# A change to a kernel

A Trainium2 kernel in raw Bass for eight cores. Each change is traced through the code before it is run; then its result is given, and at the end why.

## The inputs

From the reference program:

~~~python
kernel_name = 'mk_recurrent_d1_jaxref_4096_8803b8'
def setup_inputs(seed: int = 0):
    np.random.seed(seed)
    _w = jnp.asarray
    def _L0_attn_setup():
        import jax, jax.numpy as jnp
        import numpy as np
        EMBED = 4096
        H = 32
        KV = 8
        D = EMBED // H
        REP = H // KV
        def _rope(t, cos, sin):
            t = t.reshape(*t.shape[:-1], 2, D // 2)
            t1, t2 = (t[..., 0, :], t[..., 1, :])
            return jnp.concatenate([t1 * cos - t2 * sin, t1 * sin + t2 * cos], axis=-1)
        key = jax.random.key(seed)
        ks = jax.random.split(key, 7)
        B, S = (1, 2048)
        x = jax.random.normal(ks[0], (B, S, EMBED), dtype=jnp.float32)
        wq = jax.random.normal(ks[1], (EMBED, EMBED), dtype=jnp.float32) * 0.02
        bq = jax.random.normal(ks[2], (EMBED,), dtype=jnp.float32) * 0.02
        wk = jax.random.normal(ks[3], (EMBED, KV * D), dtype=jnp.float32) * 0.02
        bk = jax.random.normal(ks[4], (KV * D,), dtype=jnp.float32) * 0.02
        wv = jax.random.normal(ks[5], (EMBED, KV * D), dtype=jnp.float32) * 0.02
        bv = jax.random.normal(ks[6], (KV * D,), dtype=jnp.float32) * 0.02
        return {'x': x, 'wq': wq, 'bq': bq, 'wk': wk, 'bk': bk, 'wv': wv, 'bv': bv}
    _L0_attn_in = _L0_attn_setup()
    def _L0_ffn_setup():
        import jax, jax.numpy as jnp
        import numpy as np
        def sparsemax(z):
            E = z.shape[-1]
            z_sorted = -jnp.sort(-z, axis=-1)
            z_cum = jnp.cumsum(z_sorted, axis=-1)
            k = jnp.arange(1, E + 1, dtype=z.dtype)
            support = 1.0 + k * z_sorted > z_cum
            k_z = jnp.sum(support, axis=-1, keepdims=True)
            tau_sum = jnp.take_along_axis(z_cum, k_z.astype(jnp.int32) - 1, axis=-1)
            tau = (tau_sum - 1.0) / k_z.astype(z.dtype)
            return jnp.maximum(z - tau, 0.0)
        key = jax.random.key(seed)
        ks = jax.random.split(key, 6)
        B, S, D_IN, D_OUT, E, R = (8, 2048, 4096, 4096, 8, 16)
        x = jax.random.normal(ks[0], (B, S, D_IN), dtype=jnp.float32)
        W_base = jax.random.normal(ks[1], (D_OUT, D_IN), dtype=jnp.float32) * D_IN ** (-0.5)
        b_base = jax.random.normal(ks[2], (D_OUT,), dtype=jnp.float32) * 0.01
        W_router = jax.random.normal(ks[3], (E, D_IN), dtype=jnp.float32) * D_IN ** (-0.5)
        b_router = jnp.zeros((E,), dtype=jnp.float32)
        lora_A = jax.random.normal(ks[4], (E, D_IN, R), dtype=jnp.float32) * D_IN ** (-0.5)
        lora_B = jnp.zeros((E, R, D_OUT), dtype=jnp.float32)
        return {'x': x, 'W_base': W_base, 'b_base': b_base, 'W_router': W_router, 'b_router': b_router, 'lora_A': lora_A, 'lora_B': lora_B}
    _L0_ffn_in = _L0_ffn_setup()
    _d = {
        "L0_attn_x": _L0_attn_in["x"],
        "L0_attn_wq": _L0_attn_in["wq"],
        "L0_attn_bq": _L0_attn_in["bq"],
        "L0_attn_wk": _L0_attn_in["wk"],
        "L0_attn_bk": _L0_attn_in["bk"],
        "L0_attn_wv": _L0_attn_in["wv"],
        "L0_attn_bv": _L0_attn_in["bv"],
        "L0_ffn_W_base": _L0_ffn_in["W_base"],
        "L0_ffn_b_base": _L0_ffn_in["b_base"],
        "L0_ffn_W_router": _L0_ffn_in["W_router"],
        "L0_ffn_b_router": _L0_ffn_in["b_router"],
        "L0_ffn_lora_A": _L0_ffn_in["lora_A"],
        "L0_ffn_lora_B": _L0_ffn_in["lora_B"],
    }
    _x0 = _d["L0_attn_x"]
    _d["L0_attn_x"] = jax.random.normal(jax.random.fold_in(jax.random.key(seed), 1), (4, 2048, 4096), dtype=_x0.dtype)
    del _x0
    return _d
~~~

## The kernel

This version passes the check below.

~~~python
import numpy as np
from contextlib import ExitStack
import concourse.bass as bass
import concourse.mybir as mybir
from concourse.bass_utils import run_bass_kernel_spmd
F32 = mybir.dt.float32
BF16 = mybir.dt.bfloat16
AF = mybir.ActivationFunctionType
ALU = mybir.AluOpType
AX = mybir.AxisListType.X
DM = 4096
SEQ = 2048
NH = 16
NKV = 4
NT = 16
RSC = 0.08838834764831843
GUARD = (1.02 * RSC) ** 2
PRO = 64
FILLS = [("K", 0, b) for b in range(4)] + [("Q", 0, b) for b in range(4)]
for _h in range(NH):
    FILLS += [("G", _h, b) for b in range(4)]
    if _h % 4 == 1 and _h // 4 < 3:
        FILLS += [("K", _h // 4 + 1, b) for b in range(4)]
    if _h < NH - 1:
        FILLS += [("Q", _h + 1, b) for b in range(4)]
NMM = {"K": 32, "Q": 32, "G": 33}
COST = {"K": 1, "Q": 1, "G": 1}
def plan():
    steps = [[] for _ in range(PRO + 64 * NH)]
    done = [0] * len(FILLS)
    def spread(which, at):
        total = sum(NMM[FILLS[f][0]] * COST[FILLS[f][0]] for f in which)
        spent, k, j = 0, 0, 0
        for i, st in enumerate(at):
            while k < len(which) and spent * len(at) < total * (i + 1):
                f = which[k]
                kind = FILLS[f][0]
                need = (total * (i + 1) - spent * len(at) + COST[kind] * len(at) - 1) // (COST[kind] * len(at))
                n = min(NMM[kind] - j, max(1, need))
                steps[st].append((f, j, j + n))
                spent += n * COST[kind]
                j += n
                if j == NMM[kind]:
                    done[f] = st
                    k, j = k + 1, 0
    spread(list(range(8)), list(range(PRO)))
    f0 = 8
    for h in range(NH):
        n = 4 + (4 if h % 4 == 1 and h // 4 < 3 else 0) + (4 if h < NH - 1 else 0)
        base = PRO + 64 * h
        if h < NH - 1:
            spread(list(range(f0, f0 + n)), list(range(base, base + 64)))
        else:
            for b in range(4):
                spread([f0 + b], list(range(base + (0, 10, 24, 38)[b], base + (10, 24, 38, 52)[b])))
        f0 += n
    return steps, done
STEPS, DONE = plan()
ROPES = [f for f in range(len(FILLS)) if FILLS[f][0] != "G"]
GATES = [f for f in range(len(FILLS)) if FILLS[f][0] == "G"]
ROPE_OF = {f: i for i, f in enumerate(ROPES)}
GATE_OF = {(FILLS[f][1], FILLS[f][2]): i for i, f in enumerate(GATES)}
ROPE_Q = {(FILLS[f][1], FILLS[f][2]): i for i, f in enumerate(ROPES) if FILLS[f][0] == "Q"}
def at_step(fills, later, first=0):
    out = {}
    for i, f in enumerate(fills):
        out.setdefault(DONE[f] + later + (first if DONE[f] < PRO else 0), []).append(i)
    return out
ROPE_EV, ROPE_DO, ROPE_SQ = at_step(ROPES, 1), at_step(ROPES, 2), at_step(ROPES, 5)
ROPE_PT, ROPE_NM, ROPE_MX = at_step(ROPES, 6), at_step(ROPES, 8, 4), at_step(ROPES, 9, 4)
GATE_U, GATE_T, GATE_Y = at_step(GATES, 1), at_step(GATES, 3), at_step(GATES, 4)
LAST = PRO + 64 * NH + 10
BLOCKS = [FILLS[f][:2] for f in range(0, len(FILLS), 4)]
NB = len(BLOCKS)
BLOCK_AT = {}
for _w in range(2, NB):
    BLOCK_AT.setdefault(DONE[4 * (_w - 2) + 3] + 1, []).append(_w)
def av_steps(n):
    i = n % 16
    if n == 64 * NH:
        return [n - 3, n - 2, n - 1]
    if i == 0:
        return [n - 3, n - 2, n - 1] if n else []
    return [n - 3] if i >= 3 else []
def build_nc():
    nc = bass.Bass("TRN2", target_bir_lowering=False)
    xb = nc.dram_tensor("xb", [SEQ, DM], F32, kind="ExternalInput").ap()
    xr = nc.dram_tensor("xr", [64, 128, 512], F32, kind="ExternalInput").ap()
    wvp = nc.dram_tensor("wvp", [128, 32 * 512], F32, kind="ExternalInput").ap()
    law = nc.dram_tensor("law", [128, 32 * 136], F32, kind="ExternalInput").ap()
    wblk = nc.dram_tensor("wblk", [NB, 128, 33 * 128], F32, kind="ExternalInput").ap()
    bq2 = nc.dram_tensor("bq2", [128, NH], F32, kind="ExternalInput").ap()
    bk2 = nc.dram_tensor("bk2", [128, NKV], F32, kind="ExternalInput").ap()
    bb2 = nc.dram_tensor("bb2", [128, NH], F32, kind="ExternalInput").ap()
    bvr = nc.dram_tensor("bvr", [1, 512], F32, kind="ExternalInput").ap()
    brr = nc.dram_tensor("brr", [1, 8], F32, kind="ExternalInput").ap()
    cosf = nc.dram_tensor("cosf", [128, SEQ], F32, kind="ExternalInput").ap()
    ssin = nc.dram_tensor("ssin", [128, SEQ], F32, kind="ExternalInput").ap()
    i128 = nc.dram_tensor("i128", [128, 128], F32, kind="ExternalInput").ap()
    m32 = nc.dram_tensor("m32", [128, 128], F32, kind="ExternalInput").ap()
    out = nc.dram_tensor("out", [64, 128, 512], F32, kind="ExternalOutput").ap()
    es = ExitStack()
    SB = lambda n, sh, d: es.enter_context(nc.sbuf_tensor(n, sh, d))
    with es:
        xnt = SB("xnt", [128, 4 * 32 * 512], BF16)
        vt = SB("vt", [128, 16 * 4 * 130], BF16)
        ar = SB("ar", [128, 32000], BF16)
        c_id = SB("c_id", [128, 128], BF16)
        c_m32 = SB("c_m32", [128, 128], BF16)
        c_bq = SB("c_bq", [128, NH], F32)
        c_bk = SB("c_bk", [128, NKV], F32)
        c_bb = SB("c_bb", [128, NH], F32)
        c_br = SB("c_br", [128, 8], F32)
        c_eps = SB("c_eps", [128, 1], F32)
        c_scr = SB("c_scr", [128, 1], F32)
        kmx = SB("kmx", [128, 4], F32)
        part = SB("part", [128, 32], BF16)
        nmx = SB("nmx", [128, 2], F32)
        kmax2 = SB("kmax2", [128, 2], F32)
        qmx = SB("qmx", [128, 8], F32)
        bnd2 = SB("bnd2", [128, 8], F32)
        c_half = SB("c_half", [128, 1], F32)
        root = SB("root", [128, 8], F32)
        cneg = SB("cneg", [128, 8], F32)
        rz = SB("rz", [128, 4], F32)
        bank = [es.enter_context(nc.psum_tensor(f"pb{i}", [128, 512], F32)) for i in range(8)]
        xn4 = xnt[:].rearrange("p (tb fc c) -> p tb fc c", tb=4, c=512)
        vt4 = vt[:].rearrange("p (t k c) -> p t k c", t=16, c=130)
        def b16(o, n):
            return ar[:, o // 2:o // 2 + n]
        def f32(o, n):
            return ar[:, o // 2:o // 2 + 2 * n].bitcast(F32)
        wslot = [b16(0, 4224), b16(8448, 4224)]
        c_cos, c_sin = b16(16896, 2048), b16(20992, 2048)
        qch = [b16(25088 + 1024 * i, 512) for i in range(5)]
        qraw, qsw = b16(30208, 512), b16(31232, 512)
        exps = [b16(32256 + 1024 * i, 512) for i in range(4)]
        ych = [b16(36352 + 1024 * i, 512) for i in range(4)]
        turned, wide, wideT = b16(44544, 512), f32(45568, 32), f32(45696, 32)
        ubuf, tbuf, prod = f32(40448, 512), f32(42496, 512), f32(44544, 512)
        xo = [f32(46592, 512), f32(48640, 512)]
        yfeat = b16(50688, 512)
        hwT = b16(51712, 2048)
        kt = [b16(55808, 2048), b16(59904, 2048)]
        wv4 = b16(0, 16384).rearrange("p (k fc c) -> p k fc c", k=4, c=128)
        xs = [b16(32768, 4096), b16(40960, 4096), b16(51712, 4096)]
        bvrow = f32(49152, 512)
        law3 = b16(32768, 4352).rearrange("p (fc c) -> p fc c", c=136)
        bst = f32(60416, 48)
        mv = f32(60608, 2)
        sdv, rsd, nmr = f32(60616, 1), f32(60620, 1), f32(60624, 1)
        htok = b16(59904, 2048)
        zl, rv, mf = f32(41984, 128), f32(42496, 128), f32(43008, 128)
        tau, sr, cnt, rc = f32(43520, 16), f32(43584, 16), f32(43648, 16), f32(43712, 16)
        z3, rv3, mf3 = (a.rearrange("p (t c) -> p t c", c=8) for a in (zl, rv, mf))
        sem = lambda n: es.enter_context(nc.semaphore(n))
        s_cst, s_id, s_m32, s_law, s_cs = sem("s_cst"), sem("s_id"), sem("s_m32"), sem("s_law"), sem("s_cs")
        s_x = [sem("s_x0"), sem("s_x1"), sem("s_x2")]
        s_wv = [sem(f"s_wv{i}") for i in range(4)]
        s_w = [sem("s_w0"), sem("s_w1")]
        s_xl = [sem("s_xl0"), sem("s_xl1")]
        s_out = [sem("s_out0"), sem("s_out1")]
        s_yt = sem("s_yt")
        s_tr, s_v, s_lg, s_fill, s_s, s_av = sem("s_tr"), sem("s_v"), sem("s_lg"), sem("s_fill"), sem("s_s"), sem("s_av")
        s_prt = sem("s_prt")
        s_nrm, s_htr = sem("s_nrm"), sem("s_htr")
        s_fev = [sem("s_fev0"), sem("s_fev1")]
        s_sd, s_tev, s_exp, s_sq, s_t, s_hwT = sem("s_sd"), sem("s_tev"), sem("s_exp"), sem("s_sq"), sem("s_t"), sem("s_hwT")
        s_ini, s_var, s_xn, s_vadd, s_lev, s_hw = sem("s_ini"), sem("s_var"), sem("s_xn"), sem("s_vadd"), sem("s_lev"), sem("s_hw")
        s_rope, s_nmax, s_bq, s_y, s_avf, s_res = sem("s_rope"), sem("s_nmax"), sem("s_bq"), sem("s_y"), sem("s_avf"), sem("s_res")
        s_root, s_bnd = sem("s_root"), sem("s_bnd")
        block = es.enter_context(nc.Block())
        @block.gpsimd
        def _(e):
            def x_load(t):
                e.dma_start(out=xs[t % 3], in_=xb[128 * t:128 * t + 128, :]).then_inc(s_x[t % 3], 16)
            def wv_load(k):
                e.dma_start(out=wv4[:, k, :, :].rearrange("p fc c -> p (fc c)"),
                            in_=wvp[:, 4096 * k:4096 * k + 4096]).then_inc(s_wv[k], 16)
            x_load(0)
            e.dma_start(out=c_id[:], in_=i128).then_inc(s_id, 16)
            e.dma_start(out=c_m32[:], in_=m32).then_inc(s_m32, 16)
            x_load(1)
            wv_load(0)
            x_load(2)
            wv_load(1)
            for t in range(3, NT):
                e.wait_ge(s_tr, 4 * (t - 2))
                x_load(t)
                if t < 5:
                    wv_load(t - 1)
            e.wait_ge(s_tr, 4 * NT)
            e.dma_start(out=law3.rearrange("p fc c -> p (fc c)"), in_=law).then_inc(s_law, 16)
            e.wait_ge(s_v, NT)
            e.dma_start(out=wslot[0], in_=wblk[0]).then_inc(s_w[0], 16)
            e.dma_start(out=c_cos, in_=cosf).then_inc(s_cs, 16)
            e.dma_start(out=c_sin, in_=ssin).then_inc(s_cs, 16)
            e.dma_start(out=wslot[1], in_=wblk[1]).then_inc(s_w[1], 16)
            for st in range(LAST):
                for r in ROPE_MX.get(st, ()):
                    kind, h, b = FILLS[ROPES[r]]
                    if kind == "Q":
                        u = 4 * h + b
                        e.wait_ge(s_bq, u + 1)
                        e.tensor_tensor(root[:, u % 8:u % 8 + 1], bnd2[:, u % 8:u % 8 + 1], c_half[:],
                                        ALU.pow).then_inc(s_root, 1)
                        e.wait_ge(s_root, u + 1)
                        e.tensor_scalar(cneg[:, u % 8:u % 8 + 1], root[:, u % 8:u % 8 + 1], -1.0, None,
                                        ALU.mult).then_inc(s_bnd, 1)
                for w in BLOCK_AT.get(st, ()):
                    e.wait_ge(s_fill, 4 * (w - 2) + 4)
                    e.dma_start(out=wslot[w % 2], in_=wblk[w]).then_inc(s_w[w % 2], 16)
        @block.sync
        def _(e):
            e.dma_start(out=c_bq[:], in_=bq2).then_inc(s_cst, 16)
            e.dma_start(out=c_bk[:], in_=bk2).then_inc(s_cst, 16)
            e.dma_start(out=c_bb[:], in_=bb2).then_inc(s_cst, 16)
            e.dma_start(out=c_br[:], in_=brr.partition_broadcast(128)).then_inc(s_cst, 16)
            e.dma_start(out=bvrow, in_=bvr.partition_broadcast(128)).then_inc(s_cst, 16)
            e.wait_ge(s_vadd, NT)
            for u in range(2):
                e.dma_start(out=xo[u], in_=xr[u]).then_inc(s_xl[u], 16)
            for st in range(LAST):
                n = st - PRO
                for g in GATE_Y.get(st, ()):
                    e.wait_ge(s_y, g + 1)
                    if g >= 1:
                        e.wait_ge(s_yt, 16 * g)
                    if g >= 4:
                        e.wait_ge(s_avf, g - 3)
                    e.dma_start_transpose(out=ych[g % 4].rearrange("p (t c) -> p t c", c=128), in_=yfeat).then_inc(s_yt, 16)
                if n % 16 == 1 and 1 < n <= 64 * NH + 1:
                    u = n // 16 - 1
                    e.wait_ge(s_res, u + 1)
                    e.dma_start(out=out[u], in_=xo[u % 2]).then_inc(s_out[u % 2], 16)
                    if u + 2 < 64:
                        e.wait_ge(s_out[u % 2], 16 * (u // 2 + 1))
                        e.dma_start(out=xo[u % 2], in_=xr[u + 2]).then_inc(s_xl[u % 2], 16)
            e.wait_ge(s_out[0], 16 * 32)
            e.wait_ge(s_out[1], 16 * 32)
        @block.vector
        def _(e):
            e.memset(vt4[:, :, :, 128:130], 2.0)
            e.memset(c_half[:], 0.5)
            e.memset(c_eps[:], 1e-5).then_inc(s_ini, 1)
            def vadd(t):
                e.wait_ge(s_v, t + 1)
                if t == 0:
                    e.wait_ge(s_cst, 80)
                e.tensor_tensor(vt4[:, t, :, 0:128], bank[4 + t % 4][:].rearrange("p (k c) -> p k c", c=128),
                                bvrow.rearrange("p (k c) -> p k c", c=128), ALU.add).then_inc(s_vadd, 1)
            for t in range(NT):
                x = xs[t % 3]
                e.wait_ge(s_x[t % 3], 16 * (t // 3 + 1))
                for i in range(8):
                    e.bn_stats(bst[:, 6 * i:6 * i + 6], x[:, 512 * i:512 * i + 512])
                e.drain()
                e.bn_aggr(mv, bst).then_inc(s_var, 1)
                e.wait_ge(s_sd, t + 1)
                e.reciprocal(rsd, sdv)
                e.drain()
                e.tensor_scalar(nmr, mv[:, 0:1], rsd, -1.0, ALU.mult, ALU.mult)
                e.drain()
                e.tensor_scalar(x, x, rsd, nmr, ALU.mult, ALU.add).then_inc(s_xn, 1)
                if t == 4:
                    vadd(0)
                if t == 5:
                    vadd(1)
                    vadd(2)
                if t >= 5:
                    vadd(t - 2)
            vadd(NT - 2)
            vadd(NT - 1)
            for t in range(NT):
                e.wait_ge(s_lg, t + 1)
                e.tensor_tensor(z3[:, t, :], bank[t % 2][:, 128:136], c_br[:], ALU.add)
                e.tensor_copy(htok[:, 128 * t:128 * t + 128], bank[t % 2][:, 0:128]).then_inc(s_lev, 1)
            tau_b = tau.unsqueeze(2).to_broadcast([128, 16, 8])
            def sparse_first():
                e.drain()
                e.reduce_sum(tau, z3, axis=AX)
                e.drain()
                e.tensor_scalar(tau, tau, -1.0, 0.125, ALU.add, ALU.mult)
            def sparse_turn():
                e.drain()
                e.tensor_tensor(rv3, z3, tau_b, ALU.subtract)
                e.drain()
                e.tensor_scalar(rv, rv, 0.0, None, ALU.max)
                e.drain()
                e.tensor_scalar(mf, rv, 1e30, 1.0, ALU.mult, ALU.min)
                e.reduce_sum(sr, rv3, axis=AX)
                e.drain()
                e.reduce_sum(cnt, mf3, axis=AX)
                e.drain()
                e.reciprocal(rc, cnt)
                e.drain()
                e.scalar_tensor_tensor(out=sr, in0=sr, scalar=-1.0, in1=rc, op0=ALU.add, op1=ALU.mult)
                e.drain()
                e.tensor_tensor(tau, tau, sr, ALU.add)
            def sparse_end():
                e.drain()
                e.tensor_tensor(rv3, z3, tau_b, ALU.subtract)
                e.drain()
                e.tensor_scalar(rv, rv, 0.0, None, ALU.max)
                e.drain()
                h3 = htok.rearrange("p (g c) -> p g c", c=16)
                e.tensor_tensor(h3, h3, rv.unsqueeze(2).to_broadcast([128, 128, 16]), ALU.mult).then_inc(s_hw, 1)
            def finish(u):
                h, b = u // 4, u % 4
                e.wait_ge(s_av, 16 * (u + 1))
                e.wait_ge(s_yt, 16 * (GATE_OF[(h, b)] + 1))
                e.wait_ge(s_xl[u % 2], 16 * (u // 2 + 1))
                for k in range(2):
                    zc = bank[3 + k][:].rearrange("p (i c) -> p i c", c=256)[:, :, 128]
                    e.reciprocal(rz[:, 2 * k:2 * k + 2], zc)
                e.drain()
                if u >= 1:
                    e.wait_ge(s_res, u)
                for i in range(4):
                    mm = e.scalar_tensor_tensor(out=prod[:, 128 * i:128 * i + 128],
                                                in0=bank[3 + i // 2][:, 256 * (i % 2):256 * (i % 2) + 128],
                                                scalar=rz[:, i:i + 1], in1=ych[b][:, 128 * i:128 * i + 128],
                                                op0=ALU.mult, op1=ALU.mult)
                mm.then_inc(s_avf, 1)
                e.drain()
                e.tensor_tensor(xo[u % 2], prod, xo[u % 2], ALU.add).then_inc(s_res, 1)
            def rope(r):
                f = ROPES[r]
                kind, h, b = FILLS[f]
                e.wait_ge(s_fev[f % 2], f // 2 + 1)
                if r == 0:
                    e.wait_ge(s_cs, 32)
                if r >= 1:
                    e.wait_ge(s_prt, r)
                e.tensor_copy(qsw[0:64, :], qraw[64:128, :])
                e.tensor_copy(qsw[64:128, :], qraw[0:64, :])
                e.drain()
                e.tensor_tensor(qraw, qraw, c_cos[:, 512 * b:512 * b + 512], ALU.mult)
                e.tensor_tensor(qsw, qsw, c_sin[:, 512 * b:512 * b + 512], ALU.mult)
                e.drain()
                if kind == "Q":
                    c = 4 * h + b
                    if c >= 5:
                        e.wait_ge(s_s, 16 * (c - 4))
                    dst = qch[c % 5]
                else:
                    if h >= 2:
                        e.wait_ge(s_s, 256 * (h - 1))
                    dst = kt[h % 2][:, 512 * b:512 * b + 512]
                e.tensor_tensor(dst, qraw, qsw, ALU.add).then_inc(s_rope, 1)
            def norm_part(r, ends):
                e.wait_ge(s_sq, r + 1)
                if ends:
                    e.wait_ge(s_res, ends)
                if r >= 1:
                    e.wait_ge(s_prt, r)
                if r >= 2:
                    e.wait_ge(s_nrm, r - 1)
                e.transpose(turned, qsw)
                e.drain()
                with nc.allow_low_precision(reason="quarter sums of the squares in the norm bound, as the squares"):
                    e.reduce_sum(part[:, 16 * (r % 2):16 * (r % 2) + 16], turned.rearrange("p (b j) -> p b j", j=32),
                                 axis=AX).then_inc(s_prt, 1)
            def norm_max(r, ends):
                kind, h, b = FILLS[ROPES[r]]
                e.wait_ge(s_nrm, r + 1)
                if ends:
                    e.wait_ge(s_res, ends)
                e.reduce_max(nmx[:, r % 2:r % 2 + 1], bank[7][:, 0:16], axis=AX).then_inc(s_nmax, 1)
                e.drain()
                e.tensor_copy(wide, nmx[:, r % 2:r % 2 + 1].to_broadcast([128, 32]))
                e.drain()
                e.transpose(wideT, wide)
                e.drain()
                if kind == "K":
                    e.reduce_max(kmx[:, b:b + 1], wideT, axis=AX)
                    if b == 3:
                        e.drain()
                        e.reduce_max(kmax2[:, h % 2:h % 2 + 1], kmx[:], axis=AX)
                else:
                    u = 4 * h + b
                    e.reduce_max(qmx[:, u % 8:u % 8 + 1], wideT, axis=AX)
                    e.drain()
                    e.tensor_scalar(bnd2[:, u % 8:u % 8 + 1], qmx[:, u % 8:u % 8 + 1], kmax2[:, h // 4 % 2:h // 4 % 2 + 1], GUARD,
                                    ALU.mult, ALU.mult).then_inc(s_bq, 1)
            def gate_u(g):
                f = GATES[g]
                h = FILLS[f][1]
                e.wait_ge(s_fill, f + 1)
                if g >= 1:
                    e.wait_ge(s_y, g)
                e.tensor_scalar(ubuf, bank[5 + f % 2][:], c_bb[:, h:h + 1], None, ALU.add).then_inc(s_fev[f % 2], 1)
            def gate_y(g):
                e.wait_ge(s_t, g + 1)
                if g >= 1:
                    e.wait_ge(s_yt, 16 * g)
                e.scalar_tensor_tensor(out=yfeat, in0=tbuf, scalar=1.0, in1=ubuf,
                                       op0=ALU.add, op1=ALU.mult).then_inc(s_y, 1)
            for st in range(LAST):
                n = st - PRO
                if n % 16 == 1 and 1 < n <= 64 * NH + 1:
                    finish(n // 16 - 1)
                if st == 0:
                    sparse_first()
                if st in range(2, 42, 5):
                    sparse_turn()
                if st == 44:
                    sparse_end()
                for g in GATE_U.get(st, ()):
                    gate_u(g)
                for g in GATE_Y.get(st, ()):
                    gate_y(g)
                for r in ROPE_DO.get(st, ()):
                    rope(r)
                ends = min(max((n - 1) // 16, 0), 64)
                for r in ROPE_PT.get(st, ()):
                    norm_part(r, ends)
                for r in ROPE_MX.get(st, ()):
                    norm_max(r, ends)
        @block.scalar
        def _(e):
            e.wait_ge(s_ini, 1)
            e.activation(c_scr[:], c_eps[:], AF.Sqrt, bias=c_eps[:], scale=1.0)
            for t in range(NT):
                e.wait_ge(s_var, t + 1)
                e.activation(sdv, mv[:, 1:2], AF.Sqrt, bias=c_eps[:], scale=1.0).then_inc(s_sd, 1)
                tb, c0 = t // 4, 128 * (t % 4)
                for i in range(4):
                    e.wait_ge(s_tr, t * 4 + i + 1)
                    e.copy(xn4[:, tb, 8 * i:8 * i + 8, c0:c0 + 128],
                           bank[i][:].bitcast(BF16).rearrange("p (fc c) -> p fc c", c=128)).then_inc(s_tev, 1)
            for st in range(LAST):
                n = st - PRO
                if 0 <= n < 64 * NH:
                    u = n // 16
                    if n % 16 == 0:
                        e.wait_ge(s_bnd, u + 1)
                    e.wait_ge(s_s, n + 1)
                    if n >= 4:
                        e.wait_ge(s_av, n - 3)
                    e.activation(exps[n % 4], bank[n % 3][:], AF.Exp, bias=cneg[:, u % 8:u % 8 + 1],
                                 scale=RSC).then_inc(s_exp, 1)
                for r in ROPE_EV.get(st, ()):
                    f = ROPES[r]
                    kind, h, b = FILLS[f]
                    e.wait_ge(s_fill, f + 1)
                    if r == 0:
                        e.wait_ge(s_cst, 80)
                    else:
                        e.wait_ge(s_rope, r)
                    e.activation(qraw, bank[5 + f % 2][:], AF.Identity,
                                 bias=(c_bq if kind == "Q" else c_bk)[:, h:h + 1], scale=1.0).then_inc(s_fev[f % 2], 1)
                for g in GATE_T.get(st, ()):
                    f = GATES[g]
                    e.wait_ge(s_fev[f % 2], f // 2 + 1)
                    if g >= 1:
                        e.wait_ge(s_y, g)
                    e.activation(tbuf, ubuf, AF.Tanh, bias=0.0, scale=0.5).then_inc(s_t, 1)
                for r in ROPE_SQ.get(st, ()):
                    kind, h, b = FILLS[ROPES[r]]
                    e.wait_ge(s_rope, r + 1)
                    src = qch[(4 * h + b) % 5] if kind == "Q" else kt[h % 2][:, 512 * b:512 * b + 512]
                    e.activation(qsw, src, AF.Square, bias=0.0, scale=1.0).then_inc(s_sq, 1)
                if st == 50:
                    for k in range(2):
                        e.wait_ge(s_htr, k + 1)
                        e.copy(hwT[:, 1024 * k:1024 * k + 1024], bank[3 + k][:].bitcast(BF16)).then_inc(s_hwT, 1)
        @block.tensor
        def _(e):
            def tile_of(t):
                return xn4[:, t // 4, :, 128 * (t % 4):128 * (t % 4) + 128]
            def turn(t):
                if t == 0:
                    e.wait_ge(s_id, 16)
                e.wait_ge(s_xn, t + 1)
                for i in range(4):
                    if t >= 1:
                        e.wait_ge(s_tev, 4 * (t - 1) + i + 1)
                    pt = bank[i][:].bitcast(BF16)
                    for j in range(8):
                        fc = 8 * i + j
                        mm = e.transpose(pt[:, 128 * j:128 * j + 128], xs[t % 3][:, 128 * fc:128 * fc + 128], c_id[:])
                    mm.then_inc(s_tr, 1)
            def value(t, k, n):
                e.wait_ge(s_tev, 4 * t + 4)
                e.wait_ge(s_wv[k + n - 1], 16)
                if t >= 4:
                    e.wait_ge(s_vadd, t - 3)
                for fc in range(32):
                    mm = e.matmul(bank[4 + t % 4][:, 128 * k:128 * (k + n)], tile_of(t)[:, fc, :],
                                  wv4[:, k:k + n, fc, :], start=fc == 0, stop=fc == 31)
                if k + n == 4:
                    mm.then_inc(s_v, 1)
            turn(0)
            value(0, 0, 1)
            turn(1)
            value(1, 0, 1)
            value(0, 1, 1)
            turn(2)
            value(1, 1, 1)
            value(2, 0, 1)
            value(2, 1, 1)
            value(0, 2, 1)
            value(1, 2, 1)
            turn(3)
            value(2, 2, 1)
            value(3, 0, 1)
            value(3, 1, 1)
            value(3, 2, 1)
            value(0, 3, 1)
            turn(4)
            value(1, 3, 1)
            value(2, 3, 1)
            value(3, 3, 1)
            for t in range(4, NT):
                if t + 1 < NT:
                    turn(t + 1)
                value(t, 0, 4)
            e.wait_ge(s_law, 16)
            for t in range(NT):
                if t >= 2:
                    e.wait_ge(s_lev, t - 1)
                else:
                    e.wait_ge(s_tev, 4 * NT)
                for fc in range(32):
                    mm = e.matmul(bank[t % 2][:, 0:136], tile_of(t)[:, fc, :], law3[:, fc, :], start=fc == 0, stop=fc == 31)
                mm.then_inc(s_lg, 1)
            def fill(f, j0, j1):
                kind, h, b = FILLS[f]
                w = f // 4
                ps = bank[5 + f % 2]
                wt = wslot[w % 2]
                if j0 == 0:
                    if f % 4 == 0:
                        e.wait_ge(s_w[w % 2], 16 * (w // 2 + 1))
                    if f == 0:
                        e.wait_ge(s_vadd, NT)
                    elif f == 1:
                        e.wait_ge(s_vadd, NT)
                    else:
                        e.wait_ge(s_fev[f % 2], f // 2)
                for j in range(j0, j1):
                    if kind == "G":
                        if f == GATES[0] and j == 32:
                            e.wait_ge(s_hwT, 2)
                        mm = e.matmul(ps[:], wt[:, 128 * j:128 * j + 128],
                                      xn4[:, b, j, :] if j < 32 else hwT[:, 512 * b:512 * b + 512],
                                      start=j == 0, stop=j == 32)
                    else:
                        mm = e.matmul(ps[:], wt[:, 128 * j:128 * j + 128], xn4[:, b, j, :], start=j == 0, stop=j == 31)
                if j1 == NMM[kind]:
                    mm.then_inc(s_fill, 1)
            def values(m):
                u, i = m // 16, m % 16
                e.wait_ge(s_exp, m + 1)
                if m == 0:
                    e.wait_ge(s_hwT, 2)
                elif i == 0:
                    e.wait_ge(s_avf, u)
                for k in range(4):
                    mm = e.matmul(bank[3 + k // 2][:, 256 * (k % 2):256 * (k % 2) + 129],
                                  exps[m % 4][:, 128 * k:128 * k + 128], vt4[:, i, u // 16, 0:129],
                                  start=i == 0 and k % 2 == 0, stop=i == 15, skip_group_check=True)
                mm.then_inc(s_av, 1)
            for st in range(PRO + 64 * NH + 1):
                n = st - PRO
                if 0 <= n < 64 * NH:
                    u, i = n // 16, n % 16
                    h, b = u // 4, u % 4
                    if i == 0:
                        e.wait_ge(s_rope, ROPE_Q[(h, b)] + 1)
                    if n < 3:
                        e.wait_ge(s_lev, NT)
                    else:
                        e.wait_ge(s_exp, n - 2)
                    e.matmul(bank[n % 3][:], kt[h // 4 % 2][:, 128 * i:128 * i + 128], qch[u % 5],
                             start=True, stop=True).then_inc(s_s, 1)
                if st < PRO + 64 * NH:
                    for f, j0, j1 in STEPS[st]:
                        fill(f, j0, j1)
                for r in ROPE_NM.get(st, ()):
                    e.wait_ge(s_prt, r + 1)
                    if r >= 1:
                        e.wait_ge(s_nmax, r)
                    else:
                        e.wait_ge(s_m32, 16)
                        e.wait_ge(s_lev, NT)
                    e.matmul(bank[7][:, 0:16], c_m32[:], part[:, 16 * (r % 2):16 * (r % 2) + 16],
                             start=True, stop=True).then_inc(s_nrm, 1)
                if st == 48:
                    e.wait_ge(s_hw, 1)
                    for t in range(NT):
                        mm = e.transpose(bank[3 + t // 8][:].bitcast(BF16)[:, 128 * (t % 8):128 * (t % 8) + 128],
                                         htok[:, 128 * t:128 * t + 128], c_id[:])
                        if t % 8 == 7:
                            mm.then_inc(s_htr, 1)
                if n >= 0:
                    for m in av_steps(n):
                        values(m)
    return nc
def _host_consts():
    inv = 10000.0 ** (-(np.arange(0, 128, 2, dtype=np.float64) / 128.0))
    t = np.arange(SEQ, dtype=np.float64)
    ang = inv[:, None] * t[None, :]
    cos = np.cos(ang)
    sin = np.sin(ang)
    return dict(cosf=np.concatenate([cos, cos], 0).astype(np.float32),
                ssin=np.concatenate([-sin, sin], 0).astype(np.float32),
                m32=np.tile(np.eye(32, dtype=np.float32), (4, 4)),
                i128=np.eye(128, dtype=np.float32))
def _cols(m):
    return np.ascontiguousarray(m.reshape(32, 128, -1).transpose(1, 0, 2).reshape(128, -1))
_NC = None
def kernel(L0_attn_x, L0_attn_wq, L0_attn_bq, L0_attn_wk, L0_attn_bk, L0_attn_wv,
           L0_attn_bv, L0_ffn_W_base, L0_ffn_b_base, L0_ffn_W_router, L0_ffn_b_router,
           L0_ffn_lora_A, L0_ffn_lora_B):
    global _NC
    if _NC is None:
        _NC = build_nc()
    nc = _NC
    x = np.ascontiguousarray(np.asarray(L0_attn_x, dtype=np.float32))
    wq, bq = np.asarray(L0_attn_wq, np.float32), np.asarray(L0_attn_bq, np.float32)
    wk, bk = np.asarray(L0_attn_wk, np.float32), np.asarray(L0_attn_bk, np.float32)
    wv, bv = np.asarray(L0_attn_wv, np.float32), np.asarray(L0_attn_bv, np.float32)
    wb, bb = np.asarray(L0_ffn_W_base, np.float32).T, np.asarray(L0_ffn_b_base, np.float32)
    la = np.asarray(L0_ffn_lora_A, np.float32).transpose(1, 0, 2).reshape(DM, 128)
    lb = np.asarray(L0_ffn_lora_B, np.float32).reshape(128, DM)
    wr = np.asarray(L0_ffn_W_router, np.float32).T
    C = _host_consts()
    C["law"] = _cols(np.concatenate([la, wr], 1))
    C["brr"] = np.ascontiguousarray(np.asarray(L0_ffn_b_router, np.float32).reshape(1, 8))
    halves = []
    for p in range(2):
        m = dict(C)
        wblk = np.zeros((NB, 128, 33 * 128), np.float32)
        for i, (kind, h) in enumerate(BLOCKS):
            if kind == "K":
                c0 = (p * NKV + h) * 128
                wblk[i, :, :4096] = _cols(wk[:, c0:c0 + 128])
            else:
                c0 = (p * NH + h) * 128
                wblk[i, :, :4096] = _cols((wq if kind == "Q" else wb)[:, c0:c0 + 128])
                if kind == "G":
                    wblk[i, :, 4096:] = lb[:, c0:c0 + 128]
        m["wblk"] = wblk
        m["wvp"] = np.concatenate([_cols(wv[:, c:c + 128]) for c in range(p * 512, p * 512 + 512, 128)], 1)
        m["bq2"] = np.ascontiguousarray(bq[p * 2048:p * 2048 + 2048].reshape(NH, 128).T)
        m["bk2"] = np.ascontiguousarray(bk[p * 512:p * 512 + 512].reshape(NKV, 128).T)
        m["bvr"] = np.ascontiguousarray(bv[p * 512:p * 512 + 512].reshape(1, 512))
        m["bb2"] = np.ascontiguousarray(bb[p * 2048:p * 2048 + 2048].reshape(NH, 128).T)
        halves.append(m)
    in_maps = []
    for c in range(8):
        m = dict(halves[c % 2])
        xc = x[c // 2]
        m["xb"] = xc
        xh = xc[:, (c % 2) * 2048:(c % 2) * 2048 + 2048].reshape(4, 4, 128, NH, 128)
        m["xr"] = np.ascontiguousarray(xh.transpose(3, 0, 2, 1, 4).reshape(64, 128, 512))
        in_maps.append(m)
    res = run_bass_kernel_spmd(nc, in_maps, core_ids=list(range(8)))
    outp = np.empty((4, SEQ, DM), dtype=np.float32)
    for c in range(8):
        o = res.results[c]["out"].reshape(NH, 4, 128, 4, 128).transpose(1, 3, 2, 0, 4)
        outp[c // 2, :, (c % 2) * 2048:(c % 2) * 2048 + 2048] = o.reshape(SEQ, 2048)
    return outp
~~~

## The check

Each version is built for the chip and then run in the instruction-level simulator with its race detector on. The run must end, and the outputs must be finite and agree with the reference within bounds. A version can fail by a data race, a semaphore race, a deadlock, NaN or inf, wrong values, a read of memory that it has not written, or a refusal by the build. The simulator fills memory that was never written with NaN and refuses most reads of bytes that still belong to an earlier tile.

## Change 1, to the kernel above

~~~diff
--- before.py
+++ after.py
@@ -13,6 +13,7 @@
 NH = 16
 NKV = 4
 NT = 16
+NPT = 5
 RSC = 0.08838834764831843
 GUARD = (1.02 * RSC) ** 2
 PRO = 64
@@ -135,13 +136,14 @@
         qch = [b16(25088 + 1024 * i, 512) for i in range(5)]
         qraw, qsw = b16(30208, 512), b16(31232, 512)
         exps = [b16(32256 + 1024 * i, 512) for i in range(4)]
-        ych = [b16(36352 + 1024 * i, 512) for i in range(4)]
+        yft = [b16(36352 + 1024 * i, 512) for i in range(3)]
+        yc = b16(39424, 512)
         turned, wide, wideT = b16(44544, 512), f32(45568, 32), f32(45696, 32)
         ubuf, tbuf, prod = f32(40448, 512), f32(42496, 512), f32(44544, 512)
         xo = [f32(46592, 512), f32(48640, 512)]
-        yfeat = b16(50688, 512)
         hwT = b16(51712, 2048)
         kt = [b16(55808, 2048), b16(59904, 2048)]
+        yps = bank[7][:, 256:512]
         wv4 = b16(0, 16384).rearrange("p (k fc c) -> p k fc c", k=4, c=128)
         xs = [b16(32768, 4096), b16(40960, 4096), b16(51712, 4096)]
         bvrow = f32(49152, 512)
@@ -149,6 +151,7 @@
         bst = f32(60416, 48)
         mv = f32(60608, 2)
         sdv, rsd, nmr = f32(60616, 1), f32(60620, 1), f32(60624, 1)
+        id32, m32f = f32(51200, 128), f32(61952, 128)
         htok = b16(59904, 2048)
         zl, rv, mf = f32(41984, 128), f32(42496, 128), f32(43008, 128)
         tau, sr, cnt, rc = f32(43520, 16), f32(43584, 16), f32(43648, 16), f32(43712, 16)
@@ -156,30 +159,34 @@
         sem = lambda n: es.enter_context(nc.semaphore(n))
         s_cst, s_id, s_m32, s_law, s_cs = sem("s_cst"), sem("s_id"), sem("s_m32"), sem("s_law"), sem("s_cs")
         s_x = [sem("s_x0"), sem("s_x1"), sem("s_x2")]
+        s_xp = [[sem(f"s_xp{t}_{q}") for q in range(4)] for t in range(NPT)]
         s_wv = [sem(f"s_wv{i}") for i in range(4)]
         s_w = [sem("s_w0"), sem("s_w1")]
         s_xl = [sem("s_xl0"), sem("s_xl1")]
         s_out = [sem("s_out0"), sem("s_out1")]
-        s_yt = sem("s_yt")
         s_tr, s_v, s_lg, s_fill, s_s, s_av = sem("s_tr"), sem("s_v"), sem("s_lg"), sem("s_fill"), sem("s_s"), sem("s_av")
-        s_prt = sem("s_prt")
+        s_prt, s_yt = sem("s_prt"), sem("s_yt")
         s_nrm, s_htr = sem("s_nrm"), sem("s_htr")
         s_fev = [sem("s_fev0"), sem("s_fev1")]
+        s_yc = sem("s_yc")
         s_sd, s_tev, s_exp, s_sq, s_t, s_hwT = sem("s_sd"), sem("s_tev"), sem("s_exp"), sem("s_sq"), sem("s_t"), sem("s_hwT")
-        s_ini, s_var, s_xn, s_vadd, s_lev, s_hw = sem("s_ini"), sem("s_var"), sem("s_xn"), sem("s_vadd"), sem("s_lev"), sem("s_hw")
+        s_ini, s_idc, s_mc, s_var, s_xn, s_vadd, s_lev, s_hw = sem("s_ini"), sem("s_idc"), sem("s_mc"), sem("s_var"), sem("s_xn"), sem("s_vadd"), sem("s_lev"), sem("s_hw")
         s_rope, s_nmax, s_bq, s_y, s_avf, s_res = sem("s_rope"), sem("s_nmax"), sem("s_bq"), sem("s_y"), sem("s_avf"), sem("s_res")
         s_root, s_bnd = sem("s_root"), sem("s_bnd")
         block = es.enter_context(nc.Block())
         @block.gpsimd
         def _(e):
             def x_load(t):
-                e.dma_start(out=xs[t % 3], in_=xb[128 * t:128 * t + 128, :]).then_inc(s_x[t % 3], 16)
+                if t < NPT:
+                    for q in range(4):
+                        e.dma_start(out=xs[t % 3][:, 1024 * q:1024 * q + 1024],
+                                    in_=xb[128 * t:128 * t + 128, 1024 * q:1024 * q + 1024]).then_inc(s_xp[t][q], 16)
+                else:
+                    e.dma_start(out=xs[t % 3], in_=xb[128 * t:128 * t + 128, :]).then_inc(s_x[t % 3], 16)
             def wv_load(k):
                 e.dma_start(out=wv4[:, k, :, :].rearrange("p fc c -> p (fc c)"),
                             in_=wvp[:, 4096 * k:4096 * k + 4096]).then_inc(s_wv[k], 16)
             x_load(0)
-            e.dma_start(out=c_id[:], in_=i128).then_inc(s_id, 16)
-            e.dma_start(out=c_m32[:], in_=m32).then_inc(s_m32, 16)
             x_load(1)
             wv_load(0)
             x_load(2)
@@ -212,6 +219,9 @@
                     e.dma_start(out=wslot[w % 2], in_=wblk[w]).then_inc(s_w[w % 2], 16)
         @block.sync
         def _(e):
+            e.dma_start(out=id32, in_=i128).then_inc(s_id, 16)
+            e.wait_ge(s_tr, 12)
+            e.dma_start(out=m32f, in_=m32).then_inc(s_m32, 16)
             e.dma_start(out=c_bq[:], in_=bq2).then_inc(s_cst, 16)
             e.dma_start(out=c_bk[:], in_=bk2).then_inc(s_cst, 16)
             e.dma_start(out=c_bb[:], in_=bb2).then_inc(s_cst, 16)
@@ -222,13 +232,6 @@
                 e.dma_start(out=xo[u], in_=xr[u]).then_inc(s_xl[u], 16)
             for st in range(LAST):
                 n = st - PRO
-                for g in GATE_Y.get(st, ()):
-                    e.wait_ge(s_y, g + 1)
-                    if g >= 1:
-                        e.wait_ge(s_yt, 16 * g)
-                    if g >= 4:
-                        e.wait_ge(s_avf, g - 3)
-                    e.dma_start_transpose(out=ych[g % 4].rearrange("p (t c) -> p t c", c=128), in_=yfeat).then_inc(s_yt, 16)
                 if n % 16 == 1 and 1 < n <= 64 * NH + 1:
                     u = n // 16 - 1
                     e.wait_ge(s_res, u + 1)
@@ -249,10 +252,15 @@
                     e.wait_ge(s_cst, 80)
                 e.tensor_tensor(vt4[:, t, :, 0:128], bank[4 + t % 4][:].rearrange("p (k c) -> p k c", c=128),
                                 bvrow.rearrange("p (k c) -> p k c", c=128), ALU.add).then_inc(s_vadd, 1)
+            e.wait_ge(s_id, 16)
+            e.tensor_copy(c_id[:], id32).then_inc(s_idc, 1)
             for t in range(NT):
                 x = xs[t % 3]
-                e.wait_ge(s_x[t % 3], 16 * (t // 3 + 1))
+                if t >= NPT:
+                    e.wait_ge(s_x[t % 3], 16 * (t // 3 - (NPT - 1 - t % 3) // 3))
                 for i in range(8):
+                    if t < NPT and i % 2 == 0:
+                        e.wait_ge(s_xp[t][i // 2], 16)
                     e.bn_stats(bst[:, 6 * i:6 * i + 6], x[:, 512 * i:512 * i + 512])
                 e.drain()
                 e.bn_aggr(mv, bst).then_inc(s_var, 1)
@@ -261,8 +269,11 @@
                 e.drain()
                 e.tensor_scalar(nmr, mv[:, 0:1], rsd, -1.0, ALU.mult, ALU.mult)
                 e.drain()
-                e.tensor_scalar(x, x, rsd, nmr, ALU.mult, ALU.add).then_inc(s_xn, 1)
+                e.tensor_scalar(x[:, :2048], x[:, :2048], rsd, nmr, ALU.mult, ALU.add).then_inc(s_xn, 1)
+                e.tensor_scalar(x[:, 2048:], x[:, 2048:], rsd, nmr, ALU.mult, ALU.add).then_inc(s_xn, 1)
                 if t == 4:
+                    e.wait_ge(s_m32, 16)
+                    e.tensor_copy(c_m32[:], m32f).then_inc(s_mc, 1)
                     vadd(0)
                 if t == 5:
                     vadd(1)
@@ -306,9 +317,8 @@
                 h3 = htok.rearrange("p (g c) -> p g c", c=16)
                 e.tensor_tensor(h3, h3, rv.unsqueeze(2).to_broadcast([128, 128, 16]), ALU.mult).then_inc(s_hw, 1)
             def finish(u):
-                h, b = u // 4, u % 4
                 e.wait_ge(s_av, 16 * (u + 1))
-                e.wait_ge(s_yt, 16 * (GATE_OF[(h, b)] + 1))
+                e.wait_ge(s_yc, u + 1)
                 e.wait_ge(s_xl[u % 2], 16 * (u // 2 + 1))
                 for k in range(2):
                     zc = bank[3 + k][:].rearrange("p (i c) -> p i c", c=256)[:, :, 128]
@@ -319,7 +329,7 @@
                 for i in range(4):
                     mm = e.scalar_tensor_tensor(out=prod[:, 128 * i:128 * i + 128],
                                                 in0=bank[3 + i // 2][:, 256 * (i % 2):256 * (i % 2) + 128],
-                                                scalar=rz[:, i:i + 1], in1=ych[b][:, 128 * i:128 * i + 128],
+                                                scalar=rz[:, i:i + 1], in1=yc[:, 128 * i:128 * i + 128],
                                                 op0=ALU.mult, op1=ALU.mult)
                 mm.then_inc(s_avf, 1)
                 e.drain()
@@ -392,9 +402,9 @@
                 e.tensor_scalar(ubuf, bank[5 + f % 2][:], c_bb[:, h:h + 1], None, ALU.add).then_inc(s_fev[f % 2], 1)
             def gate_y(g):
                 e.wait_ge(s_t, g + 1)
-                if g >= 1:
-                    e.wait_ge(s_yt, 16 * g)
-                e.scalar_tensor_tensor(out=yfeat, in0=tbuf, scalar=1.0, in1=ubuf,
+                if g >= 3:
+                    e.wait_ge(s_yt, g - 2)
+                e.scalar_tensor_tensor(out=yft[g % 3], in0=tbuf, scalar=1.0, in1=ubuf,
                                        op0=ALU.add, op1=ALU.mult).then_inc(s_y, 1)
             for st in range(LAST):
                 n = st - PRO
@@ -440,6 +450,12 @@
                         e.wait_ge(s_av, n - 3)
                     e.activation(exps[n % 4], bank[n % 3][:], AF.Exp, bias=cneg[:, u % 8:u % 8 + 1],
                                  scale=RSC).then_inc(s_exp, 1)
+                if n % 16 == 0 and 16 <= n <= 64 * NH:
+                    u = n // 16 - 1
+                    e.wait_ge(s_yt, u + 1)
+                    if u >= 1:
+                        e.wait_ge(s_avf, u)
+                    e.copy(yc, yps.bitcast(BF16)).then_inc(s_yc, 1)
                 for r in ROPE_EV.get(st, ()):
                     f = ROPES[r]
                     kind, h, b = FILLS[f]
@@ -471,9 +487,10 @@
                 return xn4[:, t // 4, :, 128 * (t % 4):128 * (t % 4) + 128]
             def turn(t):
                 if t == 0:
-                    e.wait_ge(s_id, 16)
-                e.wait_ge(s_xn, t + 1)
+                    e.wait_ge(s_idc, 1)
                 for i in range(4):
+                    if i % 2 == 0:
+                        e.wait_ge(s_xn, 2 * t + i // 2 + 1)
                     if t >= 1:
                         e.wait_ge(s_tev, 4 * (t - 1) + i + 1)
                     pt = bank[i][:].bitcast(BF16)
@@ -482,33 +499,34 @@
                         mm = e.transpose(pt[:, 128 * j:128 * j + 128], xs[t % 3][:, 128 * fc:128 * fc + 128], c_id[:])
                     mm.then_inc(s_tr, 1)
             def value(t, k, n):
-                e.wait_ge(s_tev, 4 * t + 4)
                 e.wait_ge(s_wv[k + n - 1], 16)
                 if t >= 4:
                     e.wait_ge(s_vadd, t - 3)
                 for fc in range(32):
+                    if fc % 8 == 0:
+                        e.wait_ge(s_tev, 4 * t + fc // 8 + 1)
                     mm = e.matmul(bank[4 + t % 4][:, 128 * k:128 * (k + n)], tile_of(t)[:, fc, :],
                                   wv4[:, k:k + n, fc, :], start=fc == 0, stop=fc == 31)
                 if k + n == 4:
                     mm.then_inc(s_v, 1)
             turn(0)
+            turn(1)
             value(0, 0, 1)
-            turn(1)
             value(1, 0, 1)
+            turn(2)
+            value(2, 0, 1)
             value(0, 1, 1)
-            turn(2)
             value(1, 1, 1)
-            value(2, 0, 1)
             value(2, 1, 1)
+            turn(3)
+            value(3, 0, 1)
+            value(3, 1, 1)
             value(0, 2, 1)
             value(1, 2, 1)
-            turn(3)
             value(2, 2, 1)
-            value(3, 0, 1)
-            value(3, 1, 1)
             value(3, 2, 1)
+            turn(4)
             value(0, 3, 1)
-            turn(4)
             value(1, 3, 1)
             value(2, 3, 1)
             value(3, 3, 1)
@@ -583,7 +601,7 @@
                     if r >= 1:
                         e.wait_ge(s_nmax, r)
                     else:
-                        e.wait_ge(s_m32, 16)
+                        e.wait_ge(s_mc, 1)
                         e.wait_ge(s_lev, NT)
                     e.matmul(bank[7][:, 0:16], c_m32[:], part[:, 16 * (r % 2):16 * (r % 2) + 16],
                              start=True, stop=True).then_inc(s_nrm, 1)
@@ -594,6 +612,14 @@
                                          htok[:, 128 * t:128 * t + 128], c_id[:])
                         if t % 8 == 7:
                             mm.then_inc(s_htr, 1)
+                if n >= 0 and n % 16 == 15:
+                    u = n // 16
+                    e.wait_ge(s_y, GATE_OF[(u // 4, u % 4)] + 1)
+                    if u >= 1:
+                        e.wait_ge(s_yc, u)
+                    for i in range(4):
+                        mm = e.transpose(yps.bitcast(BF16)[:, 128 * i:128 * i + 128], yft[u % 3][:, 128 * i:128 * i + 128], c_id[:])
+                    mm.then_inc(s_yt, 1)
                 if n >= 0:
                     for m in av_steps(n):
                         values(m)
~~~

### Trace

1. The diff in order.
   - `NPT = 5`.
   - `ych` and `yfeat` go; `yft` (three slots, 36352 to 39424), `yc` (39424 to 40448) and `yps = bank[7][:, 256:512]` come.
   - `id32` (51200) and `m32f` (61952) are fp32 staging areas.
   - New semaphores: `s_xp`, `s_yc`, `s_idc`, `s_mc`. `s_yt` now counts by 1.
   - Loads of x for t<5 come in quarters; the identity and m32 loads move to sync, with DVE casts.
   - `s_xn` counts two per tile, and `value` waits per 8 chunks.
   - The prologue order of `turn` and `value` changes.
   - The DMA transpose becomes four PE transposes at n%16==15 and an ACT copy at n%16==0.

2. Do the staging bytes alias anything live? `id32` covers 51200 to 51712, between `bvrow` (ends 51200) and `xs[2]` (starts 51712). `m32f` covers 61952 to 62464; the small statistics end at 60628. `htok` (59904 to 64000) covers `m32f`, but DVE writes `htok` after its own cast at t==4. Closed by DVE program order and the later `s_lg` wait.

3. Who writes `c_id` and `c_m32` before PE reads them? DVE waits `s_id` 16, casts, and increments `s_idc`; `turn(0)` waits `s_idc` 1. The other cast increments `s_mc`, and the first norm matmul waits `s_mc` 1. The sync loads are fp32 to fp32, so no cast falls on HWDGE.

4. Are the x counts right? For t=5, `16 * (5//3 - (4-2)//3)` = 16, the first use of `s_x[2]`. t=6 gives 16*(2-1)=16, t=7 gives 16*(2-1)=16, and t=8 gives 16*(2-0)=32. Each quarter of t<5 has its own semaphore, awaited before the even `bn_stats`. The counts agree.

5. Can the prologue lock? `turn(t)` waits `s_xn` 2t+1, then 2t+2; DVE gives two per tile. `turn(3)` needs the x load that waits `s_tr` 4, given by `turn(0)`. `turn(4)` needs `s_tr` 8, from `turn(1)`. `value(0, 3, 1)` needs the `wv` load issued after x 4. At t==4 DVE gives `s_xn` 9 and 10 before it waits for `s_m32` (issued after `s_tr` 12) and `s_v` 1. At t==5 the normalisation precedes `vadd(1)`. No cycle.

6. Do the chunk waits in `value` suffice? Chunk fc needs ACT copy fc//8 of tile t, and `4 * t + fc // 8 + 1` is that count. Banks 4 to 7 still wait `s_vadd`, t-3.

7. Gate rotation. For an ordinary head the fills total 260 matmuls over 64 steps, so G blocks end at offsets 8, 16, 24, 32 and `gate_y` runs at 12, 20, 28, 36; PE transposes at 15, 31, 47, 63. In heads with twelve fills (388) G3 ends at 21 and `gate_y` runs at 25; g=4h+3 waits `s_yt` 4h+1, given at offset 15. In the last head G ends at 9, 23, 37, 51 and Y runs at 13, 27, 41, 55. Every `s_y` comes in time, and `s_yt` g-2 frees the slot of g-3.

8. `yc`: ACT waits `s_yt` u+1 and `s_avf` u before writing; `finish(u)` waits `s_yc` u+1. PE waits `s_yc` u before it rewrites `yps`. The last copy is at n=1024, inside LAST. The layout, out[p, 128i+c] = yft[c, 128i+p], equals the removed DMA transpose. A bf16 transpose to a PSUM view with unit step and even runs is legal, and ACT may read bf16 from PSUM.

9. Bank 7 has another tenant: `e.matmul(bank[7][:, 0:16], ...)` on PE and `e.reduce_max(nmx..., bank[7][:, 0:16])` on DVE. Are the columns disjoint? Yes: `yps` starts at column 256. A `start=True` there clears written bits of the whole bank but not data, and transposes overwrite, so values survive. The Trainium skill's PSUM page, however, says two engines at once in one bank and quadrant collide even at disjoint columns, reads included.

10. Is PE's norm matmul ordered with ACT's `e.copy(yc, yps...)`? In an ordinary head the Q blocks end at offsets 40, 48, 56, 63. `ROPE_NM` is DONE+8: 48, 56, 64, 71. Offsets 48 and 64 are n%16==0, the very steps of the ACT copy. At offset 48 PE issues QK(48), its fills, then the norm matmul, which waits only `s_prt` r+1 and `s_nmax` r, both from DVE. ACT does exp(48) after `s_s` 49, then the copy after `s_yt`. Nothing makes the norm matmul wait `s_yc`; that wait stands only before the next transposes at offset 63. Nor does ACT wait `s_nrm`.

11. Do they meet in time? After QK(48) ACT has an exp of 512 columns, by the vendor row about (172+512)/1.2 = 570 ns, then a copy of similar length. PE has about four fill matmuls of about 216 ns, then the norm matmul near 860 ns, inside the copy's window. The overlap recurs each head.

12. Is the DVE side ordered? `reduce_max` at offset 57 reads bank 7; the PE transposes at 63 wait `s_y` (gate at 36) and `s_yc`, neither of which follows that read. PE's `s_nmax` wait for it comes only at the next norm matmul, at 64. Six steps usually separate them, but no semaphore does. Before the change every access in bank 7 was chained by `s_nrm` and `s_nmax`.

13. Weighing: prologue, counts, lifetimes and values close. What remains is the shared bank 7: norm matmul against ACT copy with no wait in either direction and a likely overlap, and more weakly DVE reads against PE transposes. The expected first failure is a PSUM bank conflict reported as a data race. A pass would need the detector to judge by bytes alone, where columns 0:16 and 256:512 never meet.

Verdict before the run: it fails with a data race (chance of passing: 30 in 100).

### Result

The version failed with a data race.

~~~text
PsumBankConflict: PSUM bank conflict (core 0): PE WRITE(pb7) and the earlier DVE READ(pb7) both use PSUM bank 7, partitions 0-31, and nothing orders them: the earlier instruction is DVE instruction #421 and engine PE is only synchronized with DVE instructions through #420.
Prior Instruction I-1401 : DVE TensorReduce out=[dt.float32@nmx_set+1:[[2, 128], [1, 1]]] in=[dt.float32@pb7_set:[[512, 128], [1, 16]]] op=AluOpType.max axis=AxisListType.X  update:S[s_nmax]++1
Current Instruction I-11348 :  PE Matmult out=[dt.bfloat16@pb7_set+512:[[1024, 128], [1, 128]]] in=[dt.bfloat16@c_id_set:[[128, 128], [1, 128]], dt.bfloat16@ar_set+18176:[[32000, 128], [1, 128]]] start_tensor_calc=True stop_tensor_calc=True is_transpose=True tile_size=(128, 128) tile_position=(0, 0) 
~~~

## Trying a fix

Step 12 found this pair. DVE #421 is likely `reduce_max` of r=7 at n=12; #420 is likely `gate_y(0)`, which the `s_y` wait covers. The transposes need an `s_nmax` wait. Step 10's pair needs `s_yc` before the norm matmul.

~~~diff
--- before.py
+++ after.py
@@ -604,4 +604,6 @@
                         e.wait_ge(s_mc, 1)
                         e.wait_ge(s_lev, NT)
+                    if n >= 16:
+                        e.wait_ge(s_yc, n // 16)
                     e.matmul(bank[7][:, 0:16], c_m32[:], part[:, 16 * (r % 2):16 * (r % 2) + 16],
                              start=True, stop=True).then_inc(s_nrm, 1)
@@ -616,4 +618,5 @@
                     u = n // 16
                     e.wait_ge(s_y, GATE_OF[(u // 4, u % 4)] + 1)
+                    e.wait_ge(s_nmax, sum(len(v) for s, v in ROPE_NM.items() if s <= st))
                     if u >= 1:
                         e.wait_ge(s_yc, u)
~~~

Each transpose group now follows every issued norm's `reduce_max`, and each norm matmul follows every earlier `yc` copy. With `s_nrm` and `s_yt`, this chains all four uses of bank 7. The risk is a cycle: a norm matmul at n=48 awaits the ACT copy of that step, whose exp needs only `s_s` 49 and `s_av` 45, both already issued. A norm at n%16==15 would need DVE's next step, which precedes `finish`. A hidden later fault remains possible. Chance of passing: 88 in 100.

The patched version passed the check.

The pass confirms that the reported pair is ordered and that no cycle formed; the patched version was not run on a chip. Both waits went in together, so no run shows the `s_yc` one alone. The patch cures the fault, giving up overlap: PE waits for the copy and, in an ordinary head, for the read of the norm at offset 63. False: exp needs "only `s_s` 49 and `s_av` 45"; it also waits for `s_bnd` 4.

## Why change 1 failed

The rule is from the Trainium skill's PSUM page: two engines may not use one bank and quadrant unordered, even on disjoint columns. Before the change, once the prologue's `value` sums had left it, bank 7 held only the norm matmul and its read, chained by `s_nrm` and `s_nmax`. That page says such an overlap raises `PSUM_COLLISION` and gives wrong reads, so a chip is exposed too.

The trace in hindsight. Step 12 came nearest: it named the kind of pair, a DVE read against PE transposes with no wait, but the read it named, at 57, is ordered. So "Step 12 found this pair", in the try, is true only of the kind. Step 13 ranked that kind as weaker and expected PE against ACT first.

False: step 7, "end at offsets 8": the first ends at 7, its gate at 11, not 12. Step 10, "48, 56, 64, 71": ceil(260·56/64) = 228, so the third Q block ends at 55 and its norm matmul is at 63; of the two offsets named, only 48 meets the copy. Step 11, "recurs each head": head 15 has no Q block. Step 12, "at the next norm matmul, at 64": it is at 63, before the transposes, and its `s_nmax` wait orders the read at 57; the open reads are at offset 12 in head 0, at 64 in an ordinary head, and at 46 and 62 in a head with twelve fills. Step 12, "every access in bank 7 was chained by `s_nrm` and `s_nmax`": the prologue's `value` also writes bank 7 for t%4 == 3, and those accesses are ordered by `s_v`, `s_vadd` and `s_lev`.

The PE and ACT pair stays unreported; the patched version adds an `s_yc` wait before the norm matmul. Step 13's list also leaves out a third pair: in an ordinary head the DVE read at 64 and the ACT copy of that step both use bank 7, and nothing in change 1 orders them. The patch orders them through `s_nmax` and `s_yt`.

To carry over. When a new tenant enters a PSUM bank, list every engine's access to that bank, whatever the columns, and demand that semaphores, directly or through a chain, order every two accesses by different engines that share a bank and quadrant, reads against reads included. Do this also at the prologue, where `at_step` shifts the read later than the gate that covers it elsewhere.
